# A change to a kernel

A Trainium2 kernel in Tile for eight cores. Each change is traced through the code before it is run; then its result is given, and at the end why.

## The inputs

From the reference program:

~~~python
kernel_name = 'mk_conv_preact_d2_conv_nchw384_25aa02'
def setup_float32(seed: int = 0):
    np.random.seed(seed)
    _w = jnp.asarray
    def _rec_inputs():
        import jax
        import jax.numpy as jnp
        _gk = jax.random.key(0)
        x = -0.0001538 + 1 * jax.random.normal(jax.random.fold_in(_gk, 1), (4, 384, 64, 64), jnp.float32)
        return x
    x = _rec_inputs()
    def _L0_conv_setup():
        import jax, jax.numpy as jnp
        import numpy as np
        DIM = 384
        D_STATE = 16
        D_CONV = 4
        EXPAND = 2
        D_INNER = EXPAND * DIM
        DT_RANK = DIM // 16
        B_SZ, H_SP, W_SP = (4, 64, 64)
        def _silu(v):
            return v * jax.nn.sigmoid(v)
        key = jax.random.key(0)
        ks = jax.random.split(key, 12)
        s = lambda k, shape, scale: jax.random.normal(k, shape, dtype=jnp.float32) * scale
        x = jax.random.normal(ks[0], (B_SZ, DIM, H_SP, W_SP), dtype=jnp.float32)
        inputs = {'x': x, 'ln_w': jnp.ones((DIM,), jnp.float32), 'ln_b': jnp.zeros((DIM,), jnp.float32), 'in_proj_w': s(ks[1], (2 * D_INNER, DIM), DIM ** (-0.5)), 'conv_w': s(ks[2], (D_INNER, 1, D_CONV), D_CONV ** (-0.5)), 'conv_b': s(ks[3], (D_INNER,), 0.02), 'x_proj_w': s(ks[4], (DT_RANK + 2 * D_STATE, D_INNER), D_INNER ** (-0.5)), 'dt_w': s(ks[5], (D_INNER, DT_RANK), DT_RANK ** (-0.5)), 'dt_b': s(ks[6], (D_INNER,), 0.5) - 4.0, 'A_log': jnp.log(jnp.broadcast_to(jnp.arange(1, D_STATE + 1, dtype=jnp.float32), (D_INNER, D_STATE))), 'D': jnp.ones((D_INNER,), jnp.float32), 'out_proj_w': s(ks[7], (DIM, D_INNER), D_INNER ** (-0.5))}
        return inputs
    _L0_conv_all = _L0_conv_setup()
    _L0_conv_in = {k: v for k, v in _L0_conv_all.items() if k in ('ln_w', 'ln_b', 'in_proj_w', 'conv_w', 'conv_b', 'x_proj_w', 'dt_w', 'dt_b', 'A_log', 'D', 'out_proj_w', )}
    del _L0_conv_all
    def _L1_conv_setup():
        import jax, jax.numpy as jnp
        import numpy as np
        K, P, S, HEADS = (3, 1, 2, 12)
        key = jax.random.key(0)
        ks = jax.random.split(key, 6)
        B, C, H, W = (8, 384, 64, 64)
        k4h = K ** 4 * HEADS
        return {'x': jax.random.normal(ks[0], (B, C, H, W), jnp.float32), 'attn_w': jax.random.normal(ks[1], (k4h, C), jnp.float32) * 0.02, 'attn_b': jnp.zeros((k4h,), jnp.float32), 'conv_w': jax.random.normal(ks[2], (K * K * C, C), jnp.float32) * np.sqrt(2.0 / (K * K * C)), 'proj_w': jax.random.normal(ks[3], (C, C), jnp.float32) * 0.02, 'proj_b': jnp.zeros((C,), jnp.float32)}
    _L1_conv_all = _L1_conv_setup()
    _L1_conv_in = {k: v for k, v in _L1_conv_all.items() if k in ('attn_w', 'attn_b', 'conv_w', 'proj_w', 'proj_b', )}
    del _L1_conv_all
    return {
        "x": x,
        "L0_conv_ln_w": _L0_conv_in["ln_w"],
        "L0_conv_ln_b": _L0_conv_in["ln_b"],
        "L0_conv_in_proj_w": _L0_conv_in["in_proj_w"],
        "L0_conv_conv_w": _L0_conv_in["conv_w"],
        "L0_conv_conv_b": _L0_conv_in["conv_b"],
        "L0_conv_x_proj_w": _L0_conv_in["x_proj_w"],
        "L0_conv_dt_w": _L0_conv_in["dt_w"],
        "L0_conv_dt_b": _L0_conv_in["dt_b"],
        "L0_conv_A_log": _L0_conv_in["A_log"],
        "L0_conv_D": _L0_conv_in["D"],
        "L0_conv_out_proj_w": _L0_conv_in["out_proj_w"],
        "L1_conv_attn_w": _L1_conv_in["attn_w"],
        "L1_conv_attn_b": _L1_conv_in["attn_b"],
        "L1_conv_conv_w": _L1_conv_in["conv_w"],
        "L1_conv_proj_w": _L1_conv_in["proj_w"],
        "L1_conv_proj_b": _L1_conv_in["proj_b"],
    }
def setup_inputs():
    return {k: jnp.asarray(v).astype(jnp.bfloat16) for k, v in setup_float32(0).items()}
~~~

## The kernel

This version passes the check below. Parts that the changes do not touch are left out, as marked.

~~~python
import numpy as np
import concourse.bass as bass
from concourse import mybir
from concourse.replica_groups import get_cc_xor_peer_info
BF = mybir.dt.bfloat16
F32 = mybir.dt.float32
ALU = mybir.AluOpType
ACT = mybir.ActivationFunctionType
AX = mybir.AxisListType
ET = mybir.EngineType
T = 512
NCH = 8
NS = 16
HEADS = 12
PAIRS = [[0, 1], [2, 3], [4, 5], [6, 7]]
def input_shard_spec():
    return {
        "x": (("core_a", "core_b"), None, None, None),
        "L0_conv_dt_w": ("hbm", None),
        "L0_conv_dt_b": ("hbm",),
        "L0_conv_A_log": ("hbm", None),
        "L0_conv_D": ("hbm",),
        "L0_conv_out_proj_w": (None, "hbm"),
    }
def _bf16(a):
    import ml_dtypes
    return np.asarray(a, dtype=np.float32).astype(ml_dtypes.bfloat16)
def kernel(tc, ins, outs):
# ... lines 29 to 31 left out
    V, S, G, PE = nc.vector, nc.scalar, nc.gpsimd, nc.tensor
# ... lines 33 to 43 left out
    R_d = [nc.dram_tensor(f"red{k}", [128, 8, 3 * T], BF, kind="Internal") for k in range(NCH)]
    D_d = [nc.dram_tensor(f"bdiag{h}", [128, 4, 128, 8], BF, kind="Internal") for h in range(2)]
    X_d = [nc.dram_tensor(f"xdbl{k}", [56, 8, T], BF, kind="Internal") for k in range(NCH)]
    C_d = [nc.dram_tensor(f"cst{k}", [NS, T], BF, kind="Internal") for k in range(NCH)]
    attnT_d = nc.dram_tensor("attnT_d", [128, 3, 972], BF, kind="Internal")
    convT_d = nc.dram_tensor("convT_d", [9, 128, 3, 384], BF, kind="Internal")
    projT_d = nc.dram_tensor("projT_d", [128, 3, 384], BF, kind="Internal")
# ... lines 51 to 54 left out
    v_d = nc.dram_tensor("v_d", [544, 9, 384], BF, kind="Internal")
    at_d = nc.dram_tensor("at_d", [544, 9, 108], BF, kind="Internal")
    X1_d = nc.dram_tensor("x1pad", [384, 68 * 64], BF, kind="Internal")
    with tc.sbuf_pool(name="keep", bufs=1) as keep:
        ident = keep.tile([128, 128], BF, name="ident")
        ones_row = keep.tile([1, 128], BF, name="ones_row")
        V.memset(ones_row[:], 1.0)
        onesm = keep.tile([128, 128], BF, name="onesm")
        V.memset(onesm[:], 1.0)
        onesf = keep.tile([128, 128], F32, name="onesf")
        V.memset(onesf[:], 1.0)
        gmask = keep.tile([128, 3, 384], BF, name="gmask")
        flags = keep.tile([128, 4], F32, name="flags")
        st2 = keep.tile([128, 3, NCH, 6], F32, name="st2")
        hbuf = keep.tile([128, 48, 512], BF, name="hbuf")
        hflat = hbuf[:].rearrange("p a f -> p (a f)")
        convT = hflat[:, 0:10368].rearrange("p (t k o) -> p t k o", t=3, k=9)
        attnT = hflat[:, 10752:13668].rearrange("p (t o) -> p t o", t=3)
        projT = hflat[:, 13668:14820].rearrange("p (t o) -> p t o", t=3)
        xf = hflat[:, 14848:21568].rearrange("p (t r w) -> p t r w", t=3, r=35)
        attnb = keep.tile([1, 972], BF, name="attnb")
        projb32 = keep.tile([128, 3], F32, name="projb32")
        imask = keep.tile([128, 14], F32, name="imask")
        mv2 = keep.tile([128, 3, 2], F32, name="mv2")
        e2 = keep.tile([128, 3, 2, 1], F32, name="e2")
        s2 = keep.tile([128, 3], F32, name="s2")
        b2 = keep.tile([128, 3], F32, name="b2")
        def gn_sums(pool, psum, e, nq, tag):
            es = pool.tile([128, 3, 2, 3, nq], BF, name=f"es_{tag}")
            er = pool.tile([128, 3, 2, nq], F32, name=f"er_{tag}")
# ... lines 85 to 88 left out
            gp = psum.tile([128, 512], F32, name="m")
# ... lines 90 to 96 left out
        def gn_coeffs(pool, gp, nq, inv, s, b, tag):
            g = pool.tile([128, 3, 2], F32, name=f"g_{tag}")
            V.tensor_reduce(g[:], gp[:, 0:18 * nq].rearrange("p (c a b) -> p c a b", c=3, a=2), axis=AX.X, op=ALU.add)
            V.tensor_scalar(g[:], g[:], inv, None, ALU.mult)
            var = pool.tile([128, 3], F32, name=f"var_{tag}")
            V.tensor_tensor(var[:], g[:, :, 0], g[:, :, 0], ALU.mult)
            V.tensor_tensor(var[:], g[:, :, 1], var[:], ALU.subtract)
            V.tensor_scalar(var[:], var[:], 0.0, 1e-5, ALU.max, ALU.add)
            S.activation(var[:], var[:], ACT.Sqrt)
            V.reciprocal(s, var[:])
            V.scalar_tensor_tensor(b, g[:, :, 0], -1.0, s, ALU.mult, ALU.mult)
        with tc.sbuf_pool(name="mw", bufs=1) as mw, tc.sbuf_pool(name="ma", bufs=2) as ma, \
                tc.psum_pool(name="psm", bufs=2) as psm:
            inT = mw.tile([128, 3, 768], BF, name="inT")
            wb = mw.tile([128, 6], F32, name="wb")
            xpT = mw.tile([128, 3, 56], BF, name="xpT")
            dtT = mw.tile([24, 384], BF, name="dtT")
            outT = mw.tile([128, 3, 384], BF, name="outT")
            cdiag = mw.tile([128, 3, 4, 128], BF, name="cdiag")
            convb = mw.tile([128, 3], F32, name="convb")
            dtb = mw.tile([128, 3], F32, name="dtb")
            aneg = mw.tile([128, 3, NS], F32, name="aneg")
            anegT = mw.tile([128, NS, 3], F32, name="anegT")
            ddiag = mw.tile([128, 3, 128], BF, name="ddiag")
            fident = mw.tile([128, 128], BF, name="fident")
            sb1 = mw.tile([128, 6], F32, name="sb1")
            rstd = mw.tile([128, 32], BF, name="rstd")
            coef = mw.tile([128, 3, 3, 2], BF, name="coef")
            bsum = mw.tile([128, 2], F32, name="bsum")
# ... lines 126 to 128 left out
            lnsum = mw.tile([128, 2, 32], F32, name="lnsum")
            lnvar = mw.tile([128, 32], F32, name="lnvar")
            def ln_stats(psum, tb0, tb1):
                n = tb1 - tb0
                lp = psum.tile([128, 512], F32, name="m")
# ... lines 134 to 153 left out
            with tc.sbuf_pool(name="pw", bufs=1) as pw, tc.psum_pool(name="pps", bufs=4) as pps:
                wn = pw.tile([128, 6, 384], BF, name="wn")
                xpn = pw.tile([56, 384], BF, name="xpn")
                cwn = pw.tile([128, 3, 4], BF, name="cwn")
                cbn = pw.tile([128, 3], BF, name="cbn")
                lnw = pw.tile([128, 3], BF, name="lnw")
                lnb = pw.tile([128, 3], BF, name="lnb")
                dtn = pw.tile([128, 3, 24], BF, name="dtn")
                dtbn = pw.tile([128, 3], BF, name="dtbn")
                aln = pw.tile([128, 3, NS], BF, name="aln")
                dn = pw.tile([128, 3], BF, name="dn")
                on = pw.tile([128, 3, 384], BF, name="on")
                pieces_ = [(ct, q) for q in range(2) for ct in range(3)]
                def load_x(i):
                    ct, q = pieces_[i]
                    sync.dma_start(out=xall[:, ct, 2048 * q:2048 * q + 2048], in_=xin[ct, :, 2048 * q:2048 * q + 2048])
# ... lines 170 to 174 left out
                W = ins["L0_conv_in_proj_w"]
# ... lines 176 to 192 left out
                st1 = pw.tile([128, 3, 2, 2], F32, name="st1")
                junk = pw.tile([128, 2048], BF, name="junk")
# ... lines 195 to 203 left out
                cf = pw.tile([128, 3, 3], F32, name="cf")
# ... lines 205 to 209 left out
                bb = pw.tile([128, 3, 2], F32, name="bb")
                V.tensor_copy(bb[:, :, 0], sb1[:, 3:6])
                V.tensor_tensor(bb[:, :, 1], sb1[:, 3:6], sb1[:, 3:6], ALU.mult)
                bp_ = pps.tile([128, 512], F32, name="m")
# ... lines 214 to 217 left out
                lnw32 = pw.tile([128, 3], F32, name="lnw32")
                V.tensor_copy(lnw32[:], lnw[:])
                wT = pw.tile([128, 3, 768], BF, name="wT")
                wS = pw.tile([128, 3, 768], BF, name="wS")
                for ct in range(3):
                    tp = pps.tile([128, 1024], BF, name="m")
# ... lines 224 to 227 left out
                wbp = pps.tile([128, 512], F32, name="m")
# ... lines 229 to 233 left out
                for e0 in range(0, 768, 384):
                    cm = pps.tile([128, 512], F32, name="m")
# ... lines 236 to 241 left out
                tp = pps.tile([128, 1024], BF, name="m")
# ... lines 243 to 245 left out
                cw32 = pw.tile([128, 3, 4], F32, name="cw32")
# ... lines 247 to 252 left out
                tp = pps.tile([128, 1024], BF, name="m")
# ... lines 254 to 259 left out
                zd = pw.tile([128, 4096], BF, name="zd")
# ... lines 261 to 266 left out
                d32 = pw.tile([128, 3], F32, name="d32")
# ... lines 268 to 270 left out
                for j in range(3):
                    tp = pps.tile([128, 1024], BF, name="m")
# ... lines 273 to 279 left out
            ):
                LA = 12
                YL = 4
                BUSY = {5, 6, 7, 8, 9, 10, 12, 13, 14, 16, 17, 18, 20, 40, 42}
                SL = 3 * NS
                state = [dict() for _ in range(NCH)]
                xbt = mw.tile([128, 3, T + 4], BF, name="xbt")
                V.memset(xbt[:], 0.0)
                later = []
                def weight_pieces():
                    aw = ins["L1_conv_attn_w"].rearrange("(hp q) c -> q hp c", q=9)
                    for q in range(9):
                        yield aw[q], 108, attnT_d[:, :, 108 * q:108 * q + 108], 0.25
                    for k in range(9):
                        for ot in range(3):
                            r0 = 384 * k + 128 * ot
                            yield ins["L1_conv_conv_w"][r0:r0 + 128, :], 128, convT_d[k, :, :, 128 * ot:128 * ot + 128], 1.0
                    for ot in range(3):
                        yield (ins["L1_conv_proj_w"][128 * ot:128 * ot + 128, :], 128,
                               projT_d[:, :, 128 * ot:128 * ot + 128], 1.0)
                pieces = weight_pieces()
                loaded = []
                def weight_load():
                    nxt = next(pieces, None)
                    if nxt is not None:
                        src, rows, dst, scale = nxt
                        t = ma.tile([128, 384], BF, name="wload")
                        sync.dma_start(out=t[0:rows, :], in_=src)
                        loaded.append((t, rows, dst, scale))
                def weight_piece():
                    if loaded:
                        t, rows, dst, scale = loaded.pop(0)
                        tp = psm.tile([128, 1024], BF, name="m")
                        for ct in range(3):
                            PE.transpose(tp[:, 128 * ct:128 * ct + rows], t[0:rows, 128 * ct:128 * ct + 128], ident[0:rows, 0:rows])
                        def evac():
                            w = ma.tile([128, 3, 128], BF, name="wst")
                            S.mul(w[:, :, 0:rows], tp[:, 0:384].rearrange("p (a b) -> p a b", b=128)[:, :, 0:rows], scale)
                            sync.dma_start(out=dst, in_=w[:, :, 0:rows])
                        later.append(evac)
                    weight_load()
                def carry(kc, g0, g1):
                    V.tensor_tensor(state[kc]["cy"][:, g0:g1], state[kc]["a0"][:].rearrange("p n j -> p (n j)")[:, g0:g1],
                                    hbuf[:, g0:g1, T - 1], ALU.mult)
                def load_xo(kc):
                    if kc < NCH:
                        state[kc]["xo"] = ma.tile([128, 3, T], BF, name="xo", bufs=3)
                        sync.dma_start(out=state[kc]["xo"][:], in_=xin[:, :, T * kc:T * kc + T].rearrange("t p f -> p t f"))
                def feed(kc):
                    d = state[kc]
                    items = []
                    def load():
# ... lines 332 to 334 left out
                        d["xr"] = ma.tile([128, 3, T], BF, name="xr", bufs=1)
                        rp = psm.tile([128, 512], F32, name="m")
# ... lines 337 to 340 left out
                        def evac():
                            d["rb"] = ma.tile([128, T], BF, name="rb", bufs=1)
                            S.copy(d["rb"][:], rp[:])
                        later.append(evac)
                    items.append((0, load))
                    def norm():
                        V.tensor_tensor(d["xr"][:], d["xr"][:], d["rb"][:].unsqueeze(1).to_broadcast([128, 3, T]), ALU.mult)
                    def scaled(ct):
                        S.activation(d["xr"][:, ct, :], d["xo"][:, ct, :], ACT.Identity, scale=sb1[:, ct:ct + 1], bias=sb1[:, 3 + ct:4 + ct])
# ... lines 350 to 352 left out
                    def tail():
                        V.tensor_copy(xbt[:, :, 1:4], xbt[:, :, T + 1:T + 4])
                    items.append((5, tail))
                    def inp(i):
                        p = psm.tile([128, 512], F32, name="m")
                        for ct in range(3):
                            PE.matmul(p[:], inT[:, ct, 128 * i:128 * i + 128], d["xr"][:, ct, :], start=(ct == 0), stop=(ct == 2))
                        return p
                    def inproj(i):
                        p = inp(i)
                        later.append(lambda: S.activation(xbt[:, i, 4:T + 4], p[:], ACT.Identity, bias=wb[:, i:i + 1]))
                    for i in range(3):
                        items.append((6 + 2 * i, lambda i=i: inproj(i)))
                    def conv(i):
                        p = psm.tile([128, 512], F32, name="m")
                        for kk in range(4):
                            PE.matmul(p[:], cdiag[:, i, kk, :], xbt[:, i, 1 + kk:1 + kk + T], start=(kk == 0), stop=(kk == 3))
                        def evac():
                            if i == 0:
                                d["xc"] = ma.tile([128, 3, T], BF, name="xc")
                            S.activation(d["xc"][:, i, :], p[:], ACT.Silu, bias=convb[:, i:i + 1])
                        later.append(evac)
# ... lines 375 to 377 left out
                    def gate(j):
                        p = inp(3 + j)
                        def evac():
                            d["sz"][j] = ma.tile([128, T], BF, name=f"sz{j}")
                            S.activation(d["sz"][j][:], p[:], ACT.Silu, bias=wb[:, 3 + j:4 + j])
                        later.append(evac)
                    for j in range(3):
                        items.append(((16, 18, 20)[j], lambda j=j: gate(j)))
                    def xproj():
                        p = psm.tile([128, 512], F32, name="m")
                        for i in range(3):
                            PE.matmul(p[0:56, :], xpT[:, i, :], d["xc"][:, i, :], start=(i == 0), stop=(i == 2))
                        def evac():
                            d["xd"] = ma.tile([56, T], BF, name="xd")
                            S.copy(d["xd"][:], p[0:56, :])
                        later.append(evac)
                    items.append((17, xproj))
                    def xswap():
                        inc = pc.remote_dma_broadcast_einops(
                            X_d[kc][:, :, :], d["xd"][:], remote_sem=pc.sems[NCH + kc], repeat="R p f -> S p R f")
                        pc.wait_inc(pc.sems[NCH + kc], inc, acquire=[X_d[kc][:, :, :]])
                        d["xq"] = ma.tile([56, T], BF, name="xq", bufs=1)
                        sync.dma_start(out=d["xq"][:], in_=X_d[kc][:, bass.ds((pid // 2) * 2 + (1 - hb), 1), :].rearrange("p a f -> p (a f)"))
                    items.append((19, xswap))
                    def xsum():
                        V.tensor_tensor(d["xd"][:], d["xd"][:], d["xq"][:], ALU.add)
                        sync.dma_start(out=C_d[kc][:, :], in_=d["xd"][40:56, :])
                    items.append((29, xsum))
                    def btrans():
                        bp = psm.tile([128, 1024], BF, name="m")
                        for tb in range(4):
                            PE.transpose(bp[:, 64 * tb:64 * tb + 56], d["xd"][:, 128 * tb:128 * tb + 128], ident[0:56, 0:56])
                        def evac():
                            bt = ma.tile([128, 4, NS], BF, name="bt")
                            S.copy(bt[:], bp[:, 0:256].rearrange("p (a b) -> p a b", b=64)[:, :, 24:40])
                            d["cb"], d["D"] = [], []
                            for h in range(2):
# ... lines 415 to 417 left out
                                D = ma.tile([128, 4, 128, 8], BF, name="D", bufs=3)
                                sync.dma_start(out=D[:], in_=v)
                                d["D"].append(D)
                                for c2 in (2 * h, 2 * h + 1):
                                    cb = ma.tile([128, 4, T], BF, name="cb", bufs=5)
# ... lines 423 to 426 left out
                    def delta(j):
                        p = psm.tile([128, 512], F32, name="m")
                        PE.matmul(p[:], dtT[:, 128 * j:128 * j + 128], d["xd"][0:24, :], start=True, stop=True)
                        def evac():
                            if j == 0:
                                d["dt"] = ma.tile([128, 3, T], BF, name="dt")
                            S.activation(d["dt"][:, j, :], p[:], ACT.Softplus, bias=dtb[:, j:j + 1])
                        later.append(evac)
                    for j in range(3):
                        items.append(((32, 33, 36)[j], lambda j=j: delta(j)))
                    def mulu():
                        d["u"] = ma.tile([128, 3, T], BF, name="u", bufs=1)
                        V.tensor_tensor(d["u"][:], d["dt"][:], d["xc"][:], ALU.mult)
                    items.append((38, mulu))
                    def decay():
                        d["a0"] = ma.tile([128, NS, 3], F32, name="a0")
                        V.tensor_tensor(d["a0"][:], anegT[:], d["dt"][:, :, 0].unsqueeze(1).to_broadcast([128, NS, 3]), ALU.mult)
                        later.append(lambda: S.activation(d["a0"][:], d["a0"][:], ACT.Exp))
                        d["cy"] = ma.tile([128, 48], BF, name="cy")
# ... lines 446 to 448 left out
                    def utrans(tb):
                        if tb == 0:
                            d["uT"] = ma.tile([128, 4, 384], BF, name="uT")
                        tp = psm.tile([128, 1024], BF, name="m")
                        for a in range(2):
                            for j in range(3):
                                PE.transpose(tp[:, 384 * a + 128 * j:384 * a + 128 * j + 128],
                                             d["u"][:, j, 128 * (tb + a):128 * (tb + a) + 128], ident[:])
                        later.append(lambda: S.copy(d["uT"][:, tb:tb + 2, :].rearrange("p a b -> p (a b)"), tp[:, 0:768]))
# ... lines 458 to 467 left out
                def finish(k):
# ... lines 469 to 471 left out
                    def gated(j):
                        d["yg"][j] = ms.tile([128, T], BF, name=f"yg{j}")
                        V.tensor_tensor(d["yg"][j][:], d["y"][j][:], d["sz"][j][:], ALU.mult)
                    for j in range(3):
                        items.append((j + 2, lambda j=j: gated(j)))
                    def outproj(ct):
                        if ct == 0:
                            d["po"] = ms.tile([128, 3, T], BF, name="po")
                        p = psm.tile([128, 512], F32, name="m")
                        for j in range(3):
                            PE.matmul(p[:], outT[:, j, 128 * ct:128 * ct + 128], d["yg"][j][:], start=(j == 0), stop=False)
                        PE.matmul(p[:], fident[:], d["xo"][:, ct, :], start=False, stop=True)
                        later.append(lambda: S.copy(d["po"][:, ct, :], p[:]))
# ... lines 485 to 487 left out
                    def exchange():
                        inc = pc.remote_dma_broadcast_einops(
                            R_d[k][:, :, :], d["po"][:].rearrange("p t f -> p (t f)"),
                            remote_sem=pc.sems[k], repeat="R p f -> S p R f")
                        pc.wait_inc(pc.sems[k], inc, acquire=[R_d[k][:, :, :]])
                        d["xs"] = ms.tile([128, 3, T], BF, name="xs")
                        sync.dma_start(out=d["xs"][:], in_=R_d[k][:, bass.ds((pid // 2) * 2 + (1 - hb), 1), :].rearrange("p a (t f) -> p (a t) f", t=3))
                    items.append((11, exchange))
                    def combine(ct):
                        G.tensor_tensor(d["xs"][:, ct, :], d["xs"][:, ct, :], d["po"][:, ct, :], ALU.add)
                        if ct == 2:
                            sync.dma_start(out=X1_d.rearrange("(t p) f -> p t f", p=128)[:, :, 64 + T * k:64 + T * k + T],
                                           in_=d["xs"][:])
                    for ct in range(3):
                        items.append((26 + 2 * ct, lambda ct=ct: combine(ct)))
                    def stats(ct):
                        V.bn_stats(st2[:, ct, k, :], d["xs"][:, ct, :])
# ... lines 505 to 507 left out
                NG = SL * NCH
                at_, bt_, hct = {}, {}, {}
                def loc(g):
                    s = g % SL
                    return state[g // SL], g // SL, s // 3, s % 3
                def emit_exp(g):
                    d, k, n, j = loc(g)
                    a = ms.tile([128, T], F32, name="a", bufs=LA + 1)
                    S.activation(a[:], d["dt"][:, j, :], ACT.Exp, scale=aneg[:, j, n:n + 1])
                    at_[g] = a
                def emit_b(g):
                    if g >= NG:
                        return
                    d, k, n, j = loc(g)
                    bp = psb.tile([128, 512], F32, name="b")
                    tbs = (0, 1, 2, 3) if g % SL - 2 in BUSY else (0, 0, 1, 2, 3)
                    for i, tb in enumerate(tbs):
                        PE.matmul(bp[:, 128 * tb:128 * tb + 128], d["uT"][:, tb, 128 * j:128 * j + 128],
                                  d["D"][n // 8][:, tb, :, n % 8], start=True, stop=(k == 0 or i != len(tbs) - 4))
                        if k and i == len(tbs) - 4:
                            PE.matmul(bp[:, 0:1], ident[:], d["cy"][:, 3 * n + j:3 * n + j + 1], start=False, stop=True)
                    bt_[g] = bp
                def emit_scan(g):
                    d, k, n, j = loc(g)
                    h = hs[j][n]
                    V.tensor_tensor_scan(h, at_.pop(g)[:], bt_.pop(g)[:], 0.0, ALU.mult, ALU.add)
                    hc = ms.tile([128, T], BF, name="hc", bufs=6)
                    (V if g in (NG - 1, NG - 3, NG - 5) else G).tensor_tensor(hc[:], h, d["cb"][n // 4][:, n % 4, :], ALU.mult)
                    hct[g] = hc
                def emit_y(g):
                    if g < 0:
                        return
                    d, k, n, j = loc(g)
                    if n == 0:
                        d.setdefault("y", [None] * 3)[j] = psy.tile([128, 512], F32, name=f"y{j}")
                        PE.matmul(d["y"][j][:], ddiag[:, j, :], d["xc"][:, j, :], start=True, stop=False)
                    PE.matmul(d["y"][j][:], ident[:], hct.pop(g)[:], start=False, stop=(n == NS - 1))
                def flush():
                    todo = list(later)
                    later.clear()
                    for f in todo:
                        f()
                pr7 = ms.tile([128, 3, T], BF, name="pr7")
                def preload(s):
# ... lines 552 to 555 left out
                    if s == 35:
                        sync.dma_start(out=attnT, in_=attnT_d[:, :, :])
                        sync.dma_start(out=projT, in_=projT_d[:, :, :])
                        ab = ma.tile([128, 4, 384], BF, name="uT")
                        abf = ab[0:1].rearrange("p a b -> p (a b)")
                        sync.dma_start(out=abf[:, 0:972], in_=ins["L1_conv_attn_b"].rearrange("(o f) -> o f", o=1))
                        pb = ma.tile([128, NS, 3], BF, name="pb", bufs=1)
# ... lines 563 to 565 left out
                        state[7]["xe"] = ma.tile([128, 3, T], BF, name="xr", bufs=1)
# ... lines 567 to 577 left out
                def last_outproj():
                    d = state[NCH - 1]
                    d["po"] = ms.tile([128, 3, T], BF, name="po")
                    ps = [psm.tile([128, 512], F32, name="m") for _ in range(2)]
# ... lines 582 to 586 left out
                    for j in range(3):
                        emit_y(NG - 3 + j)
                        yg.append(ms.tile([128, T], BF, name=f"yg{j}"))
                        V.tensor_tensor(yg[j][:], d["y"][j][:], d["sz"][j][:], ALU.mult)
                        if j == 1:
                            ps.append(psb.tile([128, 512], F32, name="b"))
# ... lines 593 to 599 left out
                    dummy = ms.tile([128, 1], F32, name="dummy")
# ... lines 601 to 672 left out
        with (
            tc.sbuf_pool(name="la", bufs=1) as la, tc.sbuf_pool(name="lw", bufs=2) as lwk,
        ):
            xk = [la.tile([128, 3, 35 * 32], BF, name=f"xk{kj}") for kj in range(3)]
            xkr = [t_[:].rearrange("p t (r w) -> p t r w", w=32) for t_ in xk]
            o_all = la.tile([128, 3, 9, 544], BF, name="o_all")
            pooled = la.tile([128, 3, 17, 32], BF, name="pooled")
            G.memset(xkr[0][:, :, :, 0], 0.0)
            for part, (spans, a0, a1) in enumerate(((((0, 0, 5), (1, 0, 4)), 0, 4), (((0, 5, 18), (1, 4, 17)), 4, 17))):
                for ct in range(3):
                    for pr, q0, q1 in spans:
                        src = xf[:, ct, 2 * q0 + pr:2 * q1 + pr - 1:2, :]
                        o = 18 * pr
                        V.tensor_scalar(xkr[1][:, ct, o + q0:o + q1, :], src[:, :, 0:63:2], s2[:, ct:ct + 1], b2[:, ct:ct + 1],
                                        ALU.mult, ALU.add)
                        S.activation(xkr[2][:, ct, o + q0:o + q1, :], src[:, :, 1:64:2], ACT.Identity,
                                     scale=s2[:, ct:ct + 1], bias=b2[:, ct:ct + 1])
                if part == 0:
                    for kj in (1, 2):
                        V.tensor_scalar(xkr[kj][:, :, 0, :], xkr[kj][:, :, 0, :], flags[:, 1:2], None, ALU.mult)
                for pr, q0, q1 in spans:
                    o = 18 * pr
                    (G if part else V).tensor_copy(xkr[0][:, :, o + q0:o + q1, 1:32], xkr[2][:, :, o + q0:o + q1, 0:31])
                w0, w1 = 32 * a0, 32 * a1
                tt = lwk.tile([128, 14, 5, 108], BF, name="bd", bufs=1)[:].rearrange("p a b c -> p (a b c)")
                t1, t2 = (tt[:, 1248 * i:1248 * i + 1248].rearrange("p (t f) -> p t f", t=3) for i in range(2))
                V.tensor_tensor(t1[:, :, 0:w1 - w0], xk[1][:, :, 576 + w0:576 + w1], xk[1][:, :, 32 + w0:32 + w1], ALU.add)
                V.tensor_tensor(t2[:, :, 0:w1 - w0], xk[2][:, :, 576 + w0:576 + w1], xk[2][:, :, 32 + w0:32 + w1], ALU.add)
                V.tensor_tensor(pooled[:, :, a0:a1, :].rearrange("p t r w -> p t (r w)"), t1[:, :, 0:w1 - w0], t2[:, :, 0:w1 - w0], ALU.add)
            pf = pooled[:].rearrange("p t r w -> p t (r w)")
            with (
                tc.psum_pool(name="psl", bufs=1) as psl,
                tc.psum_pool(name="psv", bufs=2) as psv,
                tc.psum_pool(name="pso", bufs=2) as pso,
                tc.psum_pool(name="psq", bufs=2) as psq,
            ):
                scale = float(32 ** -0.5)
                def vconv(tl):
                    r0, nr = 4 * tl, (4 if tl < 4 else 1)
                    m = 32 * nr
                    vt = lwk.tile([128, 9, 384], BF, name="vt", bufs=1)
                    for q in range(9):
                        ki, kj = q // 3, q % 3
                        p = psv.tile([128, 512], F32, name="v")
                        for ct in range(3):
                            o_ = 32 * (18 * (ki % 2) + r0 + ki // 2)
                            PE.matmul(p[0:m, 0:384], xk[kj][:, ct, o_:o_ + m],
                                      convT[:, ct, q, :], start=(ct == 0), stop=(ct == 2))
                        if q % 2:
                            V.tensor_copy(vt[0:m, q, :], p[0:m, 0:384])
                        else:
                            S.copy(vt[0:m, q, :], p[0:m, 0:384])
                    sync.dma_start(out=v_d[128 * tl:128 * tl + m], in_=vt[0:m])
                def attn(tl):
                    p0 = 128 * tl
                    m = min(128, 544 - p0)
                    lg = psl.tile([128, 1024], F32, name="lg")
                    for a, b in ((0, 512), (512, 972)):
                        for ct in range(3):
                            PE.matmul(lg[0:m, a:b], pf[:, ct, p0:p0 + m], attnT[:, ct, a:b], start=(ct == 0), stop=False)
                        PE.matmul(lg[0:m, a:b], ones_row[:, 0:m], attnb[:, a:b], start=False, stop=True)
                    mx = lwk.tile([128, 108], F32, name="mx")
                    V.tensor_reduce(mx[0:m, :], lg[0:m, 0:972].rearrange("p (q h) -> p h q", q=9), axis=AX.X, op=ALU.max)
                    sb = lwk.tile([128, 9, 108], F32, name="sb", bufs=1)
                    V.tensor_tensor(sb[0:m], lg[0:m, 0:972].rearrange("p (q h) -> p q h", q=9),
                                    mx[0:m, :].unsqueeze(1).to_broadcast([m, 9, 108]), ALU.subtract)
                    ex = lwk.tile([128, 9, 108], BF, name="ex", bufs=1)
                    S.activation(ex[0:m], sb[0:m], ACT.Exp, scale=scale)
                    sm = lwk.tile([128, 108], F32, name="sm")
                    V.tensor_reduce(sm[0:m, :], ex[0:m].rearrange("p q h -> p h q"), axis=AX.X, op=ALU.add)
                    rc = lwk.tile([128, 108], F32, name="rc")
                    V.reciprocal(rc[0:m, :], sm[0:m, :])
                    if tl == 4:
                        V.tensor_scalar(rc[0:m, :], rc[0:m, :], flags[0:m, 2:3], None, ALU.mult)
                    rcb = lwk.tile([128, 108], BF, name="rcb")
                    V.tensor_copy(rcb[0:m, :], rc[0:m, :])
                    at = lwk.tile([128, 9, 108], BF, name="at")
                    V.tensor_tensor(at[0:m], ex[0:m], rcb[0:m, :].unsqueeze(1).to_broadcast([m, 9, 108]), ALU.mult)
                    S.dma_start(out=at_d[p0:p0 + m], in_=at[0:m])
                def regroup(tl):
                    vg = lwk.tile([128, 9, 384], BF, name="vg")
                    ag = lwk.tile([128, 9, 108], BF, name="ag")
                    q0 = 126 * tl
                    if tl == 4:
                        V.memset(ag[:, 2, :], 0.0)
                    for dst, src, eng in ((ag, at_d, S), (vg, v_d, sync)):
                        ng, rem = (9, 0) if tl < 4 else (2, 12)
                        eng.dma_start(out=dst[0:126, 0:ng, :],
                                      in_=src[q0:q0 + 14 * ng].rearrange("(g i) q f -> (i q) g f", i=14))
                        if rem:
                            eng.dma_start(out=dst[0:9 * rem, ng, :],
                                          in_=src[q0 + 14 * ng:q0 + 14 * ng + rem].rearrange("i q f -> (i q) f"))
                    return vg, ag
                def mix(tl, vg, ag):
                    ng = 9 if tl < 4 else 3
                    for g0_, g1_ in ((0, 5), (5, 9)):
                        g1_ = min(g1_, ng)
                        if g1_ <= g0_:
                            continue
                        w = g1_ - g0_
                        bd = lwk.tile([128, 14, 5, 108], BF, name="bd", bufs=1)
                        for i in range(14):
                            if i % 4 == 3:
                                S.activation(bd[0:126, i, 0:w, :], ag[0:126, g0_:g1_, :], ACT.Copy, scale=imask[0:126, i:i + 1])
                            else:
                                V.tensor_scalar(bd[0:126, i, 0:w, :], ag[0:126, g0_:g1_, :], imask[0:126, i:i + 1], None, ALU.mult)
                        for gg in range(g0_, g1_):
                            g0 = 126 * tl + 14 * gg
                            np_ = min(14, 544 - g0)
                            op = pso.tile([128, 3, 128], F32, name="o")
                            for h in range(HEADS):
                                hr = 32 * (h % 4)
                                PE.matmul(op[hr:hr + 32, h // 4, 0:9 * np_], vg[0:9 * np_, gg, 32 * h:32 * h + 32],
                                          bd[0:9 * np_, 0:np_, gg - g0_, 9 * h:9 * h + 9], start=True, stop=True,
                                          tile_position=(0, hr), skip_group_check=True)
                            src = op[:, :, 0:9 * np_].rearrange("c t (i p) -> c t p i", p=9)
                            S.copy(o_all[:, :, :, g0:g0 + np_], src)
                def project(rb):
                    gat = lwk.tile([128, 8, 1536], BF, name="gat")
                    fin = gat[:, 0, :].rearrange("p (t f) -> p t f", t=3)
                    m0 = 4 * rb
                    for ot in range(3):
                        p = psq.tile([128, 8, 64], F32, name="q")
                        mms = []
                        for ki in (1, 2, 0):
                            for kj in (1, 2, 0):
                                for ct in range(3):
                                    ms_ = m0 + (1 if ki == 0 else 0)
                                    rhs = o_all[:, ct, 3 * ki + kj, 32 * ms_:32 * ms_ + 128].rearrange("p (r w) -> p r w", w=32)
                                    ra = 0 if ki == 1 else 1
                                    if kj == 1:
                                        dst = p[:, ra:8:2, 0:64:2]
                                    elif kj == 2:
                                        dst = p[:, ra:8:2, 1:64:2]
                                    else:
                                        rhs = rhs[:, :, 1:32]
                                        dst = p[:, ra:8:2, 1:62:2]
                                    mms.append((dst, projT[:, ct, 128 * ot:128 * ot + 128], rhs))
                        for n_, (o_, l_, r_) in enumerate(mms):
                            PE.matmul(o_, l_, r_, start=(n_ == 0), stop=(n_ == len(mms) - 1), skip_group_check=True)
                        V.scalar_tensor_tensor(fin[:, ot, :], p[:].rearrange("p r w -> p (r w)"), projb32[:, ot:ot + 1],
                                               xf[:, ot, 1 + 8 * rb:9 + 8 * rb, :].rearrange("p r w -> p (r w)"),
                                               ALU.add, ALU.add)
                    with tc.collective(replica_groups=[list(range(8))], shared_outs=[gat[:, 1:8, :]], sems=2) as cc:
                        passed = cc.remote_sem_update_broadcast(cc.sems[1]).ins
                        for arm in tc.SwitchCoreId([ET.Pool], n=128):
                            r = arm.logical % 8
                            if r:
                                peer = get_cc_xor_peer_info(arm.logical, r)
                                cc.remote_dma(gat[:, r, :], gat[:, 0, :], remote_sem=cc.sems[0],
                                              pid=peer.peer_pid, routing_id=peer.peer_routing_id,
                                              dma_engine_mask=peer.peer_dma_mask)
                                continue
                            total = sum(bin(get_cc_xor_peer_info(arm.logical + q, q).peer_dma_mask).count("1") for q in range(1, 8))
                            cc.wait_inc(cc.sems[0], total, acquire=[gat[:, 1:8, :]])
                            for b in range(4):
                                src = gat[:, 2 * b:2 * b + 2, :].rearrange("p a (t f) -> p a t f", t=3)
                                for t_ in range(3):
                                    dst = out[b, 128 * t_:128 * t_ + 128].rearrange("p (a h) w -> p a (h w)", a=2)
                                    G.dma_start(out=dst[:, :, 512 * rb:512 * rb + 512], in_=src[:, :, t_, :])
                        cc.wait_inc(cc.sems[1], passed.remote_sem_inc(), acquire=[gat[:, 1:8, :]])
                attn(0)
                vconv(0)
                pend = regroup(0)
                for tl in range(5):
                    if tl < 4:
                        attn(tl + 1)
                        vconv(tl + 1)
                    nxt = regroup(tl + 1) if tl < 4 else None
                    mix(tl, *pend)
                    pend = nxt
                    if tl >= 1:
                        project(tl - 1)
~~~

## The check

Each version is built for the chip and then run in the instruction-level simulator with its race detector on. The run must end, and the outputs must be finite and agree with the reference within bounds. A version can fail by a data race, a semaphore race, a deadlock, NaN or inf, wrong values, a read of memory that it has not written, or a refusal by the build. The simulator fills memory that was never written with NaN and refuses most reads of bytes that still belong to an earlier tile. Tile gives a tile its slot at its first write; tiles of one tag take their slots in the order in which the code first writes them, while other ready work may be reordered; a deadlock over slots is found when the kernel is built.

## Change 1, to the kernel above

~~~diff
--- before.py
+++ after.py
@@ -678,7 +678,8 @@
             o_all = la.tile([128, 3, 9, 544], BF, name="o_all")
             pooled = la.tile([128, 3, 17, 32], BF, name="pooled")
             G.memset(xkr[0][:, :, :, 0], 0.0)
-            for part, (spans, a0, a1) in enumerate(((((0, 0, 5), (1, 0, 4)), 0, 4), (((0, 5, 18), (1, 4, 17)), 4, 17))):
+            def frame(part):
+                spans, a0, a1 = ((((0, 0, 5), (1, 0, 4)), 0, 4), (((0, 5, 18), (1, 4, 17)), 4, 17))[part]
                 for ct in range(3):
                     for pr, q0, q1 in spans:
                         src = xf[:, ct, 2 * q0 + pr:2 * q1 + pr - 1:2, :]
@@ -710,19 +711,19 @@
                 def vconv(tl):
                     r0, nr = 4 * tl, (4 if tl < 4 else 1)
                     m = 32 * nr
-                    vt = lwk.tile([128, 9, 384], BF, name="vt", bufs=1)
-                    for q in range(9):
-                        ki, kj = q // 3, q % 3
-                        p = psv.tile([128, 512], F32, name="v")
-                        for ct in range(3):
+                    for ki in range(3):
+                        vt = lwk.tile([128, 3, 384], BF, name="vt", bufs=4)
+                        for kj in range(3):
+                            p = psv.tile([128, 512], F32, name="v")
                             o_ = 32 * (18 * (ki % 2) + r0 + ki // 2)
-                            PE.matmul(p[0:m, 0:384], xk[kj][:, ct, o_:o_ + m],
-                                      convT[:, ct, q, :], start=(ct == 0), stop=(ct == 2))
-                        if q % 2:
-                            V.tensor_copy(vt[0:m, q, :], p[0:m, 0:384])
-                        else:
-                            S.copy(vt[0:m, q, :], p[0:m, 0:384])
-                    sync.dma_start(out=v_d[128 * tl:128 * tl + m], in_=vt[0:m])
+                            for ct in range(3):
+                                PE.matmul(p[0:m, 0:384], xk[kj][:, ct, o_:o_ + m], convT[:, ct, 3 * ki + kj, :],
+                                          start=(ct == 0), stop=(ct == 2))
+                            if kj == 1:
+                                V.tensor_copy(vt[0:m, kj, :], p[0:m, 0:384])
+                            else:
+                                S.copy(vt[0:m, kj, :], p[0:m, 0:384])
+                        sync.dma_start(out=v_d[128 * tl:128 * tl + m, 3 * ki:3 * ki + 3], in_=vt[0:m])
                 def attn(tl):
                     p0 = 128 * tl
                     m = min(128, 544 - p0)
@@ -772,7 +773,9 @@
                         w = g1_ - g0_
                         bd = lwk.tile([128, 14, 5, 108], BF, name="bd", bufs=1)
                         for i in range(14):
-                            if i % 4 == 3:
+                            if i % 4 == 2:
+                                G.tensor_scalar(bd[0:126, i, 0:w, :], ag[0:126, g0_:g1_, :], imask[0:126, i:i + 1], None, ALU.mult)
+                            elif i % 4 == 3:
                                 S.activation(bd[0:126, i, 0:w, :], ag[0:126, g0_:g1_, :], ACT.Copy, scale=imask[0:126, i:i + 1])
                             else:
                                 V.tensor_scalar(bd[0:126, i, 0:w, :], ag[0:126, g0_:g1_, :], imask[0:126, i:i + 1], None, ALU.mult)
@@ -791,10 +794,14 @@
                     gat = lwk.tile([128, 8, 1536], BF, name="gat")
                     fin = gat[:, 0, :].rearrange("p (t f) -> p t f", t=3)
                     m0 = 4 * rb
-                    for ot in range(3):
-                        p = psq.tile([128, 8, 64], F32, name="q")
-                        mms = []
-                        for ki in (1, 2, 0):
+                    kis = ((1, 2, 0),) if rb < 3 else ((1, 2), (0,))
+                    ps = [None] * 3
+                    def part(ot, ks):
+                        if ps[ot] is None:
+                            ps[ot] = (psq.tile([128, 8, 64], F32, name="q") if rb < 3 or ot < 2 else
+                                      psv.tile([128, 512], F32, name="v")[:].rearrange("p (r w) -> p r w", w=64))
+                        p = ps[ot]
+                        for ki in ks:
                             for kj in (1, 2, 0):
                                 for ct in range(3):
                                     ms_ = m0 + (1 if ki == 0 else 0)
@@ -807,15 +814,18 @@
                                     else:
                                         rhs = rhs[:, :, 1:32]
                                         dst = p[:, ra:8:2, 1:62:2]
-                                    mms.append((dst, projT[:, ct, 128 * ot:128 * ot + 128], rhs))
-                        for n_, (o_, l_, r_) in enumerate(mms):
-                            PE.matmul(o_, l_, r_, start=(n_ == 0), stop=(n_ == len(mms) - 1), skip_group_check=True)
-                        V.scalar_tensor_tensor(fin[:, ot, :], p[:].rearrange("p r w -> p (r w)"), projb32[:, ot:ot + 1],
-                                               xf[:, ot, 1 + 8 * rb:9 + 8 * rb, :].rearrange("p r w -> p (r w)"),
-                                               ALU.add, ALU.add)
+                                    PE.matmul(dst, projT[:, ct, 128 * ot:128 * ot + 128], rhs,
+                                              start=((ki, kj, ct) == (1, 1, 0)), stop=((ki, kj, ct) == (0, 0, 2)),
+                                              skip_group_check=True)
+                        if ks[-1] == 0:
+                            V.scalar_tensor_tensor(fin[:, ot, :], p[:, :, :].rearrange("p r w -> p (r w)"), projb32[:, ot:ot + 1],
+                                                   xf[:, ot, 1 + 8 * rb:9 + 8 * rb, :].rearrange("p r w -> p (r w)"),
+                                                   ALU.add, ALU.add)
+                    return gat, [lambda ks=ks: [part(ot, ks) for ot in range(3)] for ks in kis]
+                def gather(rb, gat):
                     with tc.collective(replica_groups=[list(range(8))], shared_outs=[gat[:, 1:8, :]], sems=2) as cc:
                         passed = cc.remote_sem_update_broadcast(cc.sems[1]).ins
-                        for arm in tc.SwitchCoreId([ET.Pool], n=128):
+                        for arm in tc.SwitchCoreId([ET.Pool, ET.SP], n=128):
                             r = arm.logical % 8
                             if r:
                                 peer = get_cc_xor_peer_info(arm.logical, r)
@@ -829,17 +839,30 @@
                                 src = gat[:, 2 * b:2 * b + 2, :].rearrange("p a (t f) -> p a t f", t=3)
                                 for t_ in range(3):
                                     dst = out[b, 128 * t_:128 * t_ + 128].rearrange("p (a h) w -> p a (h w)", a=2)
-                                    G.dma_start(out=dst[:, :, 512 * rb:512 * rb + 512], in_=src[:, :, t_, :])
+                                    sync.dma_start(out=dst[:, :, 512 * rb:512 * rb + 512], in_=src[:, :, t_, :])
                         cc.wait_inc(cc.sems[1], passed.remote_sem_inc(), acquire=[gat[:, 1:8, :]])
+                frame(0)
                 attn(0)
                 vconv(0)
+                frame(1)
                 pend = regroup(0)
+                gats = []
                 for tl in range(5):
                     if tl < 4:
                         attn(tl + 1)
                         vconv(tl + 1)
                     nxt = regroup(tl + 1) if tl < 4 else None
+                    if tl == 4:
+                        gat, runs = project(3)
+                        gats.append(gat)
+                        runs[0]()
                     mix(tl, *pend)
                     pend = nxt
-                    if tl >= 1:
-                        project(tl - 1)
+                    if tl >= 2:
+                        gather(tl - 2, gats[tl - 2])
+                    if 1 <= tl < 4:
+                        gat, runs = project(tl - 1)
+                        gats.append(gat)
+                        runs[0]()
+                runs[1]()
+                gather(3, gats[3])
~~~

### Trace

1. The diff, hunk by hunk.
 a. The `for part` loop becomes `frame(part)`. It touches `xk`, `pooled` and tag "bd".
 b. `vconv`: "vt" goes from one `[128, 9, 384]` tile to three `[128, 3, 384]` tiles, `bufs=4`, with a store for each `ki`.
 c. `mix`: planes with `i % 4 == 2` of `bd` move to `G.tensor_scalar`.
 d. `project` returns `gat` and closures. `rb == 3` splits `ki` into `(1, 2)` and `(0,)`, and its third PSUM tile comes from `psv`.
 e. `gather` holds the collective. `SwitchCoreId` takes Pool and SP, and the output DMAs move to `sync`.
 f. The driver: `frame(1)` after `vconv(0)`, `project(3)` with `runs[0]()` before `mix(4)`, gathers one trip later, `runs[1]()` at the end.

2. `frame`. Does `attn(0)` or `vconv(0)` read rows that only `frame(1)` writes? `frame(0)` writes `pr` 0 rows 0..4, `pr` 1 rows 0..3 (offset 18) and pooled rows 0..3. `attn(0)` reads `pf` 0:128, which is pooled rows 0..3. `vconv(0)` has `r0 = 0`: `ki = 0` reads rows 0..3, `ki = 1` rows 18..21, `ki = 2` rows 1..4. All are written. The `flags` scaling sits under `part == 0`, and column 0 of `xkr[0]` comes from the earlier `G.memset`. `attn(1)` and `vconv(1)` come after `frame(1)`. The spans tuple indexes to the same two entries, so this hunk holds.

3. `vconv` indices. The flat `q` was `3 * ki + kj`; `convT[:, ct, 3 * ki + kj, :]` is the same plane, and the store covers `3 * ki:3 * ki + 3`. For `tl = 4`, `m = 32`: rows 512:544. Three stores together cover all nine planes before `regroup` loads `v_d`. Each "vt" tile is filled in `[0:m]` before its DMA.

4. Space. "vt" grows from 6912 to 4 × 2304 = 9216 bytes per partition. With each tile rounded up to 32 bytes:
 - `keep`: 256 + 256 + 256 + 512 + 2304 + 32 + 576 + 49152 + 1952 + 32 + 64 + 32 + 32 + 32 + 32 = 55520.
 - `la`: 3 × 6720 + 29376 + 3264 = 52800.
 - `lw`: bd 15136, vt 9216, mx 896, sb 3904, ex 1952, sm 896, rc 896, rcb 448, at 3904, vg 13824, ag 3904, gat 49152 = 104128.
 The sum is 212448. The Trainium skill's SBUF page puts usable trn2 space at about 208 KiB. The total is a few hundred bytes below that, so the printed tiles fit narrowly.

5. PSUM banks: `psl` 2 (4 KiB `lg`), `psv` 2, `pso` 2, `psq` 2, eight in all, unchanged. Does `project(3)` starve a pool? It holds both "q" slots and one "v" slot across `mix(4)`. `mix` takes only "o", and no `vconv` follows at `tl = 4`. `project(2)` released "q" through its `V.scalar_tensor_tensor` at `tl = 3`. No slot cycle appears.

6. Accumulation in the split. `start` is set at `(1, 1, 0)` and `stop` at `(0, 0, 2)`, the first and last of the old order. Between the halves, `mix(4)` writes other banks. The PSUM page has a first matmul clear bits only in its own bank and written quadrants, so the open sums survive.

7. `G.tensor_scalar` reads `ag` and `imask` and writes `bd`, all SBUF; GpSimd is barred from PSUM only. Planes 2, 6 and 10 are written by G, 3, 7 and 11 by S, the rest by V, so all 14 are covered before the matmuls.

8. `gat`, two slots. Tiles 0 and 1 belong to `project(0)` and `project(1)`. `gather(0)` at `tl = 2` is written before `project(1)`; `gather(1)` at `tl = 3` before `project(2)`, whose `gat` reuses slot 0. `project(3)`'s `gat` reuses slot 1, after `gather(1)`; its first write is in `runs[1]`, after `gather(2)`. Order holds.

9. `gather`. The output reads now go on `sync`, and SP is named in the switch. They follow `cc.wait_inc(cc.sems[0], total, acquire=[gat[:, 1:8, :]])`. The remote sends and the final wait on `cc.sems[1]` keep their text. Nothing printed shows a changed count.

10. `project(rb)` reads of `o_all` for `rb < 3`. `mix(tl)` writes `g0 = 126 * tl + 14 * gg`, nine groups: 126 positions a trip. `project(0)` after `mix(1)`: `ki = 0` reads 32:160, written to 252. `project(1)` after `mix(2)`: up to 288, written to 378. `project(2)` after `mix(3)`: up to 416, written to 504. All are covered.

11. `project(3)`, first half. Do `ki` 1 and 2 need anything from `mix(4)`? `m0 = 4 * 3 = 12`, and for `ki` 1 or 2 `ms_ = m0`, so `rhs` is `o_all[:, ct, 3 * ki + kj, 384:512]`. `mix(0)` to `mix(3)` have written 0:504, since `mix(3)` ends at 378 + 126 = 504. Positions 504..511 are written by `mix(4)` at `gg = 0`, `g0 = 504`, `np_ = 14`: 504..517. The driver runs `runs[0]()` at `tl == 4` before `mix(tl, *pend)`. No `memset` of `o_all` is printed in this section; its only writer is `S.copy(o_all[:, :, :, g0:g0 + np_], src)`.

12. Could scheduling rescue it? The read precedes the write in program order, so dependency tracking makes `mix(4)`'s copy wait for the read, not the reverse. The very first matmul, `(1, 1, 0)`, takes positions 384..511 of plane 4 and so touches the eight missing ones. The `ki = 0` half (416:544) is correctly after `mix(4)`. In the old order, `project(3)` came entirely after `mix(4)`.

13. What do those bytes hold? `o_all` lies in pool `la`, in space used earlier by pools such as `mw` and `ma`, entered under the same `keep`. Its unwritten bytes therefore most likely still belong to an earlier tile, and such a read is refused. If some were never written they hold NaN.

14. Weighing. The frame split, `vconv`, PSUM slots, accumulation flags and `gat` rotation hold; the SBUF total is tight but fits. The fault met is certain on every schedule and every core: `runs[0]()` of `project(3)` reads `o_all` positions 504..511 before `mix(4)` writes them. The forecast is a refused read of unwritten or stale bytes, ahead of NaN in the output.

Verdict before the run: it reads memory that it has not written, or goes out of bounds (chance of passing: 4 in 100).

### Result

The version read memory that it had not written, or went out of bounds.

~~~text
concourse.bass_interp.WorkerFailure: Worker process crashed during simulation: 1 (exit code 1), 2 (exit code 1), 3 (exit code 1), 4 (exit code 1), 5 (exit code 1), 6 (exit code 1), 7 (exit code 1), 8 (exit code 1)
Worker 1 raised RuntimeError: Attempt to read data for sbuf tensor o_all_7372 (id: 1128) accessed memory that's potentially conflicting with
- xr_7031 (line 566, id: 1103)
(The other workers' errors are in this exception's `raised`, and on stderr.)
~~~

## Trying a fix

Step 11 found this fault: the refused tile `o_all_7372` is read at positions 504..511 before `mix(4)`. As step 13 expected, those bytes still belong to an earlier tile, `xr_7031` of line 566. Holding back only row 15, positions 480..511, keeps early matmuls.

~~~diff
--- before.py
+++ after.py
@@ -795,5 +795,6 @@
                     fin = gat[:, 0, :].rearrange("p (t f) -> p t f", t=3)
                     m0 = 4 * rb
-                    kis = ((1, 2, 0),) if rb < 3 else ((1, 2), (0,))
+                    kis = ((((1, 0, 4), (2, 0, 4), (0, 0, 4)),) if rb < 3 else
+                           (((1, 0, 3), (2, 0, 3)), ((1, 3, 4), (2, 3, 4), (0, 0, 4))))
                     ps = [None] * 3
                     def part(ot, ks):
@@ -802,21 +803,22 @@
                                       psv.tile([128, 512], F32, name="v")[:].rearrange("p (r w) -> p r w", w=64))
                         p = ps[ot]
-                        for ki in ks:
+                        for ki, q0, q1 in ks:
                             for kj in (1, 2, 0):
                                 for ct in range(3):
                                     ms_ = m0 + (1 if ki == 0 else 0)
-                                    rhs = o_all[:, ct, 3 * ki + kj, 32 * ms_:32 * ms_ + 128].rearrange("p (r w) -> p r w", w=32)
+                                    rhs = o_all[:, ct, 3 * ki + kj, 32 * (ms_ + q0):32 * (ms_ + q1)].rearrange("p (r w) -> p r w", w=32)
                                     ra = 0 if ki == 1 else 1
+                                    ra, rz = ra + 2 * q0, ra + 2 * q1 - 1
                                     if kj == 1:
-                                        dst = p[:, ra:8:2, 0:64:2]
+                                        dst = p[:, ra:rz:2, 0:64:2]
                                     elif kj == 2:
-                                        dst = p[:, ra:8:2, 1:64:2]
+                                        dst = p[:, ra:rz:2, 1:64:2]
                                     else:
                                         rhs = rhs[:, :, 1:32]
-                                        dst = p[:, ra:8:2, 1:62:2]
+                                        dst = p[:, ra:rz:2, 1:62:2]
                                     PE.matmul(dst, projT[:, ct, 128 * ot:128 * ot + 128], rhs,
-                                              start=((ki, kj, ct) == (1, 1, 0)), stop=((ki, kj, ct) == (0, 0, 2)),
+                                              start=((ki, kj, ct, q0) == (1, 1, 0, 0)), stop=((ki, kj, ct) == (0, 0, 2)),
                                               skip_group_check=True)
-                        if ks[-1] == 0:
+                        if ks[-1][0] == 0:
                             V.scalar_tensor_tensor(fin[:, ot, :], p[:, :, :].rearrange("p r w -> p (r w)"), projb32[:, ot:ot + 1],
                                                    xf[:, ot, 1 + 8 * rb:9 + 8 * rb, :].rearrange("p r w -> p (r w)"),
~~~

The early half of `project(3)` now reads positions 384..479 of `o_all`, all written by `mix(3)`; row 15 and `ki = 0` follow `mix(4)`. One matmul per bank keeps `start`, so the late row overwrites clear elements and then accumulates. No tile or space total changes. The risks are the one-row slices with step 2 and a fault in the moved gathers that the crash hid; both look small. Chance of passing: 84 in 100.

The patched version passed the check.

The run confirms that the early half may read rows 12 to 14 before `mix(4)`, and that the delayed gathers and shared PSUM tile bring no further fault there; it was not run on a chip. The patch cures the fault. It gives up part of the overlap: row 15 of `ki` 1 and 2 waits for `mix(4)`, at 18 more matmuls per `ot`. No hunk is proven alone.

## Why change 1 failed

A tile has to be written before it is read, and most reads of bytes still owned by an earlier tile are refused; the rule comes from the stated check. Before the change `project(3)` ran wholly after `mix(4)`, which protected these reads. By the code, a chip would feed stale bytes of eight positions into the sums of the last row block, giving wrong output; not run.

The trace in hindsight. The forecast was right. Step 11 decided it; step 12 showed that dependency tracking cannot reverse the order, and step 13 rightly preferred an earlier tile over NaN, which the message settles. Recounting the tile bytes of step 4 gives the same sum, 212448, a few hundred bytes below the limit of about 208 KiB.

Step 4 covers printed tiles and an assumed 32-byte rounding; that the build ended and a simulation began settles the space doubt. The counts of step 9 rested on unchanged text; the patched version keeps the split gather, so that doubt closes in the simulator only. The hunks of steps 5, 7 and 8 likewise survive in the patched version. So does the split of step 6, with the row as a further term of the `start` test.

To carry over. When a consumer is hoisted above the last trip of its producer, compare the highest index it reads with the highest index already written, especially where the two tile in different sizes (126 against 128 here).
